# A change to a kernel

A Trainium2 kernel in Tile for eight cores. Each change is traced through the code before it is run; then its result is given, and at the end why.

## The inputs

From the reference program:

~~~python
kernel_name = 'mk_xattn_ffn_d1_seqx_r2_be86ed'
~~~

The reference program's inputs, by name, type and shape, before any split over the cores:

~~~text
x: bfloat16 [2, 2048, 512]
ctx_1024: bfloat16 [2, 77, 512]
mask_Bx1x1xS2_ff1: bfloat16 [2, 1, 1, 77]
L0_xattn_wq: bfloat16 [512, 512]
L0_xattn_bq: bfloat16 [512]
L0_xattn_wk: bfloat16 [512, 512]
L0_xattn_bk: bfloat16 [512]
L0_xattn_wv: bfloat16 [512, 512]
L0_xattn_bv: bfloat16 [512]
L0_xattn_wo: bfloat16 [512, 512]
L0_xattn_bo: bfloat16 [512]
L0_ffn_w_q: bfloat16 [512, 2048]
L0_ffn_bn_gamma: bfloat16 [2048]
L0_ffn_bn_beta: bfloat16 [2048]
L0_ffn_keys: bfloat16 [8, 128, 2, 128]
L0_ffn_down_embed: bfloat16 [16384, 512]
L0_ffn_up_embed: bfloat16 [16384, 512]
~~~

## The kernel

This version passes the check below.

~~~python
import concourse.bass as bass
import concourse.tile as tile
from concourse import mybir
F32 = mybir.dt.float32
F32R = mybir.dt.float32r
BF = mybir.dt.bfloat16
U16 = mybir.dt.uint16
U32 = mybir.dt.uint32
ALU = mybir.AluOpType
ACT = mybir.ActivationFunctionType
AX = mybir.AxisListType
GROUPS = [list(range(8))]
def input_shard_spec():
    return {
        "x": ("core_a", ("core_b", "hbm"), None),
        "ctx_1024": ("core_a", None, None),
        "mask_Bx1x1xS2_ff1": ("core_a", None, None, None),
    }
def kernel(tc, ins, outs):
    nc = tc.nc
    x_d = ins["x"][0]
    ctx_d = ins["ctx_1024"][0]
    mask_d = ins["mask_Bx1x1xS2_ff1"]
    wd_d, wu_d = ins["L0_ffn_down_embed"], ins["L0_ffn_up_embed"]
    out = outs[0]
    NT, H, S2 = 4, 16, 77
    from contextlib import ExitStack
    with ExitStack() as st:
        cp = st.enter_context(tc.sbuf_pool(name="const", bufs=1))
        wk = st.enter_context(tc.sbuf_pool(name="work", bufs=2))
        ps = st.enter_context(tc.psum_pool(name="ps", bufs=1))
        fr = ExitStack()
        qp = fr.enter_context(tc.sbuf_pool(name="qpool", bufs=1))
        ast = ExitStack()
        ap = ast.enter_context(tc.sbuf_pool(name="attn", bufs=1))
        def psA(shape, dt=F32):
            return ps.tile(shape, dt, name="psA", tag="psA", bufs=4)
        def psB(shape, dt=F32):
            return ps.tile(shape, dt, name="psB", tag="psB", bufs=2)
        nc.scalar.preload_act_table_set("natural_log_exp_and_others")
        x_sb = cp.tile([128, NT, 512], BF, name="x_sb")
        xv = x_d.rearrange("(j p) d -> p j d", p=128)
        nc.sync.dma_start(out=x_sb[:, 0:2, :], in_=xv[:, 0:2, :])
        ctx_sb = ap.tile([S2, 512], BF, name="ctx_sb")
        nc.scalar.dma_start(out=ctx_sb[:], in_=ctx_d)
        nc.sync.dma_start(out=x_sb[:, 2:4, :], in_=xv[:, 2:4, :])
        W = {}
        for n, e in (("wk", nc.scalar), ("wq", nc.sync), ("wv", nc.sync), ("wo", nc.sync)):
            W[n] = ap.tile([128, 4, 512], BF, name=n)
            e.dma_start(out=W[n][:], in_=ins["L0_xattn_" + n].rearrange("(k p) e -> p k e", p=128))
        rows = ap.tile([40, 128], BF, name="rows")
        nc.gpsimd.dma_start(out=rows[32:36, :], in_=ins["L0_xattn_bq"].rearrange("(e p) -> e p", p=128))
        nc.gpsimd.dma_start(out=rows[36:40, :], in_=ins["L0_xattn_bk"].rearrange("(e p) -> e p", p=128))
        nc.gpsimd.dma_start(out=rows[0:16, :], in_=ins["L0_ffn_bn_gamma"].rearrange("(e p) -> e p", p=128))
        nc.gpsimd.dma_start(out=rows[16:32, :], in_=ins["L0_ffn_bn_beta"].rearrange("(e p) -> e p", p=128))
        brow = ap.tile([1, 2, 512], BF, name="brow")
        nc.scalar.dma_start(out=brow[:, 0, :], in_=ins["L0_xattn_bv"][None, :])
        nc.scalar.dma_start(out=brow[:, 1, :], in_=ins["L0_xattn_bo"][None, :])
        mrep = ap.tile([128, S2], BF, name="mrep")
        nc.scalar.dma_start(out=mrep[:], in_=mask_d[0, 0, 0, :].partition_broadcast(128))
        mcol = ap.tile([S2, 1], BF, name="mcol")
        with nc.allow_non_contiguous_dma("mask column"):
            nc.scalar.dma_start(out=mcol[:], in_=mask_d[0, 0, 0, :].unsqueeze(1))
        wqb = ap.tile([128, 4, 2048], BF, name="wqb")
        wq_v = ins["L0_ffn_w_q"].rearrange("(k p) e -> p k e", p=128)
        for k in range(4):
            nc.sync.dma_start(out=wqb[:, k, :], in_=wq_v[:, k, :])
        keys_sb = ap.tile([128, 8, 256], BF, name="keys_sb")
        nc.sync.dma_start(out=keys_sb[:], in_=ins["L0_ffn_keys"].rearrange("h k p d -> k h (p d)"))
        ident = cp.tile([128, 128], BF, name="ident")
        nc.gpsimd.memset(ident[:], 1.0)
        nc.gpsimd.affine_select(out=ident[:], in_=ident[:], pattern=[[-1, 128]], compare_op=ALU.is_equal, fill=0.0, base=0, channel_multiplier=1)
        ones = cp.tile([128, 128], BF, name="ones")
        nc.vector.memset(ones[:], 1.0)
        epst = cp.tile([128, 1], F32, name="epst")
        nc.vector.memset(epst[:], 1e-5)
        iota8 = cp.tile([128, 8], F32, name="iota8")
        nc.gpsimd.iota(iota8[:], pattern=[[1, 8]], base=0, channel_multiplier=0, allow_small_or_imprecise_dtypes=True)
        nm = ap.tile([128, NT, 128], BF, name="nm")
        nc.gpsimd.memset(nm[:], 0.0)
        identf = cp.tile([128, 128], F32, name="identf")
        nc.gpsimd.tensor_copy(identf[:], ident[:])
        selc = ap.tile([128, 4], F32, name="selc")
        nc.vector.tensor_reduce(selc[:], ident[:].rearrange("p (q g) -> p g q", g=32)[:, 0:4, :], axis=AX.X, op=ALU.add)
        sel = ap.tile([128, 4, S2], BF, name="sel")
        nc.vector.tensor_copy(sel[:], selc[:].unsqueeze(2).to_broadcast([128, 4, S2]))
        def ln_stats(mv, j, xin):
            st6 = wk.tile([128, 6], F32, name="st6", bufs=4)
            nc.vector.bn_stats(st6[:], xin)
            nc.vector.bn_aggr(mv[:, j, :], st6[:])
        def ln_rstd(rs, mv):
            nc.scalar.activation(rs, mv, ACT.Ln, bias=epst[:])
            nc.scalar.activation(rs, rs, ACT.Exp, scale=-0.5)
        mv1 = ap.tile([128, NT, 2], F32, name="mv1")
        rs1 = ap.tile([128, NT], F32, name="rs1")
        xnT = ap.tile([128, 4, 512], BF, name="xnT")
        for jj in range(2):
            for j in (2 * jj, 2 * jj + 1):
                ln_stats(mv1, j, x_sb[:, j, :])
            ln_rstd(rs1[:, 2 * jj:2 * jj + 2], mv1[:, 2 * jj:2 * jj + 2, 1])
            for j in (2 * jj, 2 * jj + 1):
                xn = wk.tile([128, 512], BF, name="xn")
                nc.vector.tensor_scalar(xn[:], x_sb[:, j, :], mv1[:, j, 0:1], rs1[:, j:j + 1], ALU.subtract, ALU.mult)
                pt = psB([128, 4, 128], BF)
                for k in range(4):
                    nc.tensor.transpose(pt[:, k, :], xn[:, k * 128:(k + 1) * 128], ident[:])
                (nc.vector.tensor_copy if j % 2 else nc.scalar.copy)(xnT[:, :, j * 128:(j + 1) * 128], pt[:])
        colT = cp.tile([128, 40], F32, name="colT")
        pg = psB([128, 40], BF)
        nc.tensor.transpose(pg[:], rows[:], ident[:40, :40])
        nc.vector.tensor_copy(colT[:], pg[:])
        SC = 32.0 ** -0.5
        nc.vector.tensor_scalar(colT[:, 32:36], colT[:, 32:36], SC, None, ALU.mult)
        mb = ap.tile([128, S2], BF, name="mb")
        nc.vector.tensor_scalar(mb[:], mrep[:], 1.0, 1.0e9, ALU.subtract, ALU.mult)
        mcb = ap.tile([S2, 1], BF, name="mcb")
        nc.vector.tensor_scalar(mcb[:], mcol[:], 1.0, 1.0e9, ALU.subtract, ALU.mult)
        mcf = ap.tile([S2, 1], F32, name="mcf")
        nc.vector.tensor_copy(mcf[:], mcb[:])
        ctxT = ap.tile([128, 4, S2], BF, name="ctxT")
        pt = psB([128, 4, S2 + 1], BF)
        for k in range(4):
            nc.tensor.transpose(pt[:, k, :S2], ctx_sb[:, k * 128:(k + 1) * 128], ident[:S2, :S2])
        nc.vector.tensor_copy(ctxT[:], pt[:, :, :S2])
        kT = ap.tile([128, 4, S2], BF, name="kT")
        for m in range(4):
            pk = psB([128, S2])
            for k in range(4):
                nc.tensor.matmul(pk[:], W["wk"][:, k, m * 128:(m + 1) * 128], ctxT[:, k, :], start=(k == 0), stop=(k == 3))
            nc.vector.tensor_scalar(kT[:, m, :], pk[:], colT[:, 36 + m:37 + m], None, ALU.add)
        qT = ap.tile([128, 4, 512], BF, name="qT")
        for m in range(4):
            pq = psA([128, 512])
            for k in range(4):
                nc.tensor.matmul(pq[:], W["wq"][:, k, m * 128:(m + 1) * 128], xnT[:, k, :], start=(k == 0), stop=(k == 3))
            nc.scalar.activation(qT[:, m, :], pq[:], ACT.Identity, scale=SC, bias=colT[:, 32 + m:33 + m])
        nmT = ap.tile([128, 512], BF, name="nmT")
        for j in range(NT):
            for q in range(4):
                pq = psA([128, 4, S2])
                r = slice(32 * q, 32 * q + 32)
                nc.tensor.matmul(pq[:], ones[32 * q:32 * q + 1, :], mb[32 * q:32 * q + 1, :].unsqueeze(1).to_broadcast([1, 4, S2]), start=True, stop=False)
                for g in range(4):
                    nc.tensor.matmul(pq[:, g, :], qT[r, g, j * 128:(j + 1) * 128], kT[r, g, :], start=False, stop=(g == 3))
                nc.vector.tensor_reduce(nm[:, j, 32 * q:32 * q + 4], pq[:], axis=AX.X, op=ALU.max, negate=True)
            pt = psB([128, 128], BF)
            nc.tensor.transpose(pt[:], nm[:, j, :], ident[:])
            nc.scalar.copy(nmT[:, j * 128:(j + 1) * 128], pt[:])
        v_sb = ap.tile([S2, 512], BF, name="v_sb")
        pv = psB([S2, 512])
        for k in range(4):
            nc.tensor.matmul(pv[:], ctxT[:, k, :], W["wv"][:, k, :], start=(k == 0), stop=False)
        nc.tensor.matmul(pv[:], ones[0:1, :S2], brow[:, 0, :], start=False, stop=True)
        nc.scalar.copy(v_sb[:], pv[:])
        aT = ap.tile([S2, H, 512], BF, name="aT")
        cT = ap.tile([128, 4, 512], BF, name="cT")
        for g in range(4):
            pss = [psA([S2, 512]) for q in range(4)]
            for q in range(4):
                r = slice(32 * q, 32 * q + 32)
                nc.tensor.matmul(pss[q][:], kT[r, g, :], qT[r, g, :], start=True, stop=False)
            for q in range(4):
                r = slice(32 * q, 32 * q + 32)
                nc.tensor.matmul(pss[q][:], sel[r, g, :], nmT[r, :], start=False, stop=True)
            for q in range(4):
                nc.scalar.activation(aT[:, 4 * g + q, :], pss[q][:], ACT.Exp, bias=mcf[:])
        for g in range(4):
            pc, pz = psB([128, 512]), psB([128, 512])
            for q in range(4):
                h = 4 * g + q
                nc.tensor.matmul(pz[32 * q:32 * q + 32, :], ones[:S2, :32], aT[:, h, :], start=True, stop=True)
            for q in range(4):
                h = 4 * g + q
                nc.tensor.matmul(pc[32 * q:32 * q + 32, :], v_sb[:, h * 32:h * 32 + 32], aT[:, h, :], start=True, stop=True)
            rz = wk.tile([128, 512], F32, name="rz")
            nc.vector.reciprocal(rz[:], pz[:])
            nc.vector.tensor_tensor(cT[:, g, :], pc[:], rz[:], ALU.mult)
        wqf = qp.tile([128, 4, 2048], F32R, name="wqf")
        for k in range(4):
            nc.gpsimd.tensor_copy(wqf[:, k, :], wqb[:, k, :])
        keysT = qp.tile([128, 16, 128], F32R, name="keysT")
        for p in range(2):
            for hh in range(2):
                pt = psB([128, 4, 128], BF)
                for h in range(4):
                    nc.tensor.transpose(pt[:, h, :], keys_sb[:, hh * 4 + h, p * 128:(p + 1) * 128], ident[:])
                nc.vector.tensor_copy(keysT[:, p * 8 + hh * 4:p * 8 + hh * 4 + 4, :], pt[:])
        x1 = cp.tile([128, NT, 512], F32, name="x1")
        x2 = cp.tile([128, NT, 512], BF, name="x2")
        x2T = cp.tile([128, 4, 512], F32R, name="x2T")
        mv2 = cp.tile([128, NT, 2], F32, name="mv2")
        rs2 = cp.tile([128, NT], F32, name="rs2")
        pos = []
        for j in range(NT):
            po = psA([128, 512])
            pos.append(po)
            nc.tensor.matmul(po[:], ident[:], x_sb[:, j, :], start=True, stop=False)
            nc.tensor.matmul(po[:], ones[0:1, :], brow[:, 1, :], start=False, stop=False)
            for k in range(4):
                nc.tensor.matmul(po[:], cT[:, k, j * 128:(j + 1) * 128], W["wo"][:, k, :], start=False, stop=(k == 3))
            ln_stats(mv2, j, po[:])
        for jj in range(2):
            ln_rstd(rs2[:, 2 * jj:2 * jj + 2], mv2[:, 2 * jj:2 * jj + 2, 1])
            for j in (2 * jj, 2 * jj + 1):
                x2f = wk.tile([128, 512], F32, name="x2f")
                nc.vector.tensor_scalar(x2f[:], pos[j][:], mv2[:, j, 0:1], rs2[:, j:j + 1], ALU.subtract, ALU.mult)
                nc.scalar.copy(x1[:, j, :], pos[j][:])
                pt = psB([128, 4, 128])
                for k in range(4):
                    nc.tensor.transpose(pt[:, k, :], x2f[:, k * 128:(k + 1) * 128], identf[:])
                (nc.vector.tensor_copy if j % 2 else nc.scalar.copy)(x2T[:, :, j * 128:(j + 1) * 128], pt[:])
                nc.gpsimd.tensor_copy(x2[:, j, :], x2f[:])
        ast.close()
        q2 = qp.tile([128, 16, 512], F32R, name="q2")
        bnA = cp.tile([128, 16], F32, name="bnA")
        bnB = cp.tile([128, 16], F32, name="bnB")
        halves = [list(range(4)) + list(range(8, 12)), list(range(4, 8)) + list(range(12, 16))]
        allsts = []
        for hh in range(2):
            stats = cp.tile([128, 8, 6], F32, name="stats%d" % hh)
            allst = cp.tile([128, 8, 48], F32, name="allst%d" % hh)
            for i, e in enumerate(halves[hh]):
                pq = psA([128, 512])
                for k in range(4):
                    nc.tensor.matmul(pq[:], wqf[:, k, e * 128:(e + 1) * 128], x2T[:, k, :], start=(k == 0), stop=(k == 3))
                nc.vector.bn_stats(stats[:, i, :], pq[:])
                nc.scalar.copy(q2[:, e, :], pq[:])
            with tc.collective(replica_groups=GROUPS, shared_outs=[allst[:]], sems=1) as cc:
                (recv,) = cc.sems
                cc.remote_dma_broadcast_einops(allst[:], stats[:].rearrange("p e s -> p (e s)"), remote_sem=recv, repeat="R p f -> S p R f")
                cc.wait_inc(recv, 16, acquire=[allst[:]])
            allsts.append(allst)
        for hh in range(2):
            av = allsts[hh][:].rearrange("p r (e o s) -> p e r o s", o=2, s=3)
            tm = wk.tile([128, 8, 8, 2], F32, name="tm")
            t2 = wk.tile([128, 8, 8, 2], F32, name="t2")
            s1 = wk.tile([128, 8], F32, name="s1")
            s2 = wk.tile([128, 8], F32, name="s2")
            mm = wk.tile([128, 8], F32, name="mm")
            nc.vector.tensor_copy(tm[:], av[:, :, :, :, 1])
            nc.vector.tensor_copy(t2[:], av[:, :, :, :, 2])
            nc.vector.tensor_reduce(s1[:], tm[:], axis=AX.XY, op=ALU.add)
            nc.vector.tensor_tensor(tm[:], tm[:], tm[:], ALU.mult)
            nc.vector.scalar_tensor_tensor(t2[:].rearrange("p e r o -> p (e r o)"), tm[:].rearrange("p e r o -> p (e r o)"), 256.0, t2[:].rearrange("p e r o -> p (e r o)"), ALU.mult, ALU.add)
            nc.vector.tensor_reduce(s2[:], t2[:], axis=AX.XY, op=ALU.add)
            nc.vector.tensor_scalar(s1[:], s1[:], 1.0 / 16, None, ALU.mult)
            nc.vector.tensor_tensor(mm[:], s1[:], s1[:], ALU.mult)
            nc.vector.scalar_tensor_tensor(s2[:], s2[:], 1.0 / 4096, mm[:], ALU.mult, ALU.subtract)
            for p in range(2):
                sl = slice(p * 8 + hh * 4, p * 8 + hh * 4 + 4)
                v4 = slice(p * 4, p * 4 + 4)
                ln_rstd(bnA[:, sl], s2[:, v4])
                nc.vector.tensor_tensor(bnA[:, sl], bnA[:, sl], colT[:, sl], ALU.mult)
                nc.vector.tensor_tensor(bnB[:, sl], s1[:, v4], bnA[:, sl], ALU.mult)
                nc.vector.tensor_tensor(bnB[:, sl], colT[:, 16 + p * 8 + hh * 4:16 + p * 8 + hh * 4 + 4], bnB[:, sl], ALU.subtract)
            for i, e in enumerate(halves[hh]):
                if i % 2:
                    nc.vector.tensor_scalar(q2[:, e, :], q2[:, e, :], bnA[:, e:e + 1], bnB[:, e:e + 1], ALU.mult, ALU.add)
                else:
                    nc.scalar.activation(q2[:, e, :], q2[:, e, :], ACT.Identity, bias=bnB[:, e:e + 1], scale=bnA[:, e:e + 1])
        idx_all = cp.tile([128, NT, 64], U32, name="idx_all")
        wgt = cp.tile([128, NT, 64], F32, name="wgt")
        def topk(j, hh):
            m8 = wk.tile([128, 2, 4, 8], F32, name="m8")
            i8 = wk.tile([128, 2, 4, 8], U16, name="i8")
            for p in range(2):
                pq = psA([128, 4, 128])
                for h in range(4):
                    e = p * 8 + hh * 4 + h
                    nc.tensor.matmul(pq[:, h, :], q2[:, e, j * 128:(j + 1) * 128], keysT[:, e, :], start=True, stop=True)
                for h in range(4):
                    nc.vector.max(m8[:, p, h, :], pq[:, h, :])
                    nc.vector.max_index(i8[:, p, h, :], m8[:, p, h, :], pq[:, h, :])
            if8 = wk.tile([128, 2, 4, 8], F32, name="if8")
            nc.vector.tensor_copy(if8[:], i8[:])
            asc = wk.tile([128, 4, 8, 8], F32, name="asc")
            nc.vector.tensor_tensor(asc[:], m8[:, 0].unsqueeze(3).to_broadcast([128, 4, 8, 8]),
                                    m8[:, 1].unsqueeze(2).to_broadcast([128, 4, 8, 8]), ALU.add)
            s8 = wk.tile([128, 4, 8], F32, name="s8")
            p8 = wk.tile([128, 32], U16, name="p8")
            for h in range(4):
                av = asc[:, h].rearrange("p i j -> p (i j)")
                nc.vector.max(s8[:, h, :], av)
                nc.vector.max_index(p8[:, h * 8:h * 8 + 8], s8[:, h, :], av)
            pij = wk.tile([128, 2, 32], U16, name="pij")
            nc.vector.tensor_scalar(pij[:, 0, :], p8[:], 3, None, ALU.logical_shift_right)
            nc.vector.tensor_scalar(pij[:, 1, :], p8[:], 7, None, ALU.bitwise_and)
            pf = wk.tile([128, 2, 32], F32, name="pf")
            nc.vector.tensor_copy(pf[:], pij[:])
            eq = wk.tile([128, 64, 8], F32, name="eq")
            nc.vector.tensor_tensor(eq[:], pf[:].rearrange("p i s -> p (i s)").unsqueeze(2).to_broadcast([128, 64, 8]),
                                    iota8[:].unsqueeze(1).to_broadcast([128, 64, 8]), ALU.is_equal)
            eqv = eq[:].rearrange("p (h s) k -> p h s k", s=8)
            nc.vector.tensor_tensor(eqv, eqv, if8[:].rearrange("p i h k -> p (i h) k").unsqueeze(2).to_broadcast([128, 8, 8, 8]), ALU.mult)
            sl = wk.tile([128, 2, 32], F32, name="sl")
            nc.vector.tensor_reduce(sl[:].rearrange("p i s -> p (i s)"), eq[:], axis=AX.X, op=ALU.add)
            nc.vector.scalar_tensor_tensor(idx_all[:, j, hh * 32:hh * 32 + 32], sl[:, 0, :], 128.0, sl[:, 1, :], ALU.mult, ALU.add)
            th = wk.tile([128, 4, 8], F32, name="th")
            t3 = wk.tile([128, 4, 8], F32, name="t3")
            nc.vector.tensor_tensor(th[:], s8[:], s8[:, :, 0:1].to_broadcast([128, 4, 8]), ALU.subtract)
            nc.scalar.activation(th[:], th[:], ACT.Tanh, scale=0.5)
            nc.vector.tensor_scalar(t3[:], th[:], -1.0, 1.0, ALU.mult, ALU.add)
            nc.vector.reciprocal(t3[:], t3[:])
            nc.vector.scalar_tensor_tensor(th[:], th[:], 1.0, t3[:], ALU.add, ALU.mult)
            ssum = wk.tile([128, 4], F32, name="ssum")
            nc.vector.tensor_reduce(ssum[:], th[:], axis=AX.X, op=ALU.add)
            nc.vector.reciprocal(ssum[:], ssum[:])
            nc.vector.tensor_tensor(wgt[:, j, hh * 32:hh * 32 + 32].rearrange("p (h k) -> p h k", k=8), th[:], ssum[:].unsqueeze(2).to_broadcast([128, 4, 8]), ALU.mult)
        for j in range(NT):
            for hh in range(2):
                topk(j, hh)
        fr.close()
        gp = st.enter_context(tc.sbuf_pool(name="gath", bufs=6))
        o_sb = cp.tile([128, NT, 512], BF, name="o_sb")
        GS = 16
        for j in range(NT):
            acc = ps.tile([128, 512], F32, name="acc", tag="acc", bufs=2)
            for s0 in range(0, 64, GS):
                hv = wk.tile([128, GS], F32, name="hv")
                for k in range(GS):
                    g = gp.tile([128, 512], BF, name="gd")
                    nc.gpsimd.indirect_dma_start(out=g[:], out_offset=None, in_=wd_d[:, :], in_offset=bass.IndirectOffsetOnAxis(ap=idx_all[:, j, s0 + k:s0 + k + 1], axis=0))
                    scr = gp.tile([128, 512], BF, name="scr", bufs=2)
                    nc.vector.scalar_tensor_tensor(scr[:], g[:], 1.0, x2[:, j, :], ALU.mult, ALU.mult, accum_out=hv[:, k:k + 1])
                av_ = wk.tile([128, GS], F32, name="av_")
                nc.scalar.activation(av_[:], hv[:], ACT.Gelu_apprx_tanh)
                nc.vector.tensor_tensor(av_[:], av_[:], wgt[:, j, s0:s0 + GS], ALU.mult)
                for k in range(GS):
                    g = gp.tile([128, 512], BF, name="gu", bufs=GS + 4)
                    nc.gpsimd.indirect_dma_start(out=g[:], out_offset=None, in_=wu_d[:, :], in_offset=bass.IndirectOffsetOnAxis(ap=idx_all[:, j, s0 + k:s0 + k + 1], axis=0))
                    dg = gp.tile([128, 128], BF, name="dg")
                    nc.vector.tensor_scalar(dg[:], ident[:], av_[:, k:k + 1], None, ALU.mult)
                    nc.tensor.matmul(acc[:], dg[:], g[:], start=(s0 + k == 0), stop=(s0 + k == 63))
            nc.vector.tensor_tensor(o_sb[:, j, :], acc[:], x1[:, j, :], ALU.add)
        every = gp.tile([128, 8, NT * 512], BF, name="every", bufs=1)
        with tc.collective(replica_groups=GROUPS, shared_outs=[every[:]], sems=1) as cc:
            (recv,) = cc.sems
            cc.remote_dma_broadcast_einops(every[:], o_sb[:].rearrange("p j d -> p (j d)"), remote_sem=recv, repeat="R p f -> S p R f")
            cc.wait_inc(recv, 16, acquire=[every[:]])
        for a in range(2):
            nc.sync.dma_start(out=out[a].rearrange("(r j p) d -> p (r j) d", j=NT, p=128),
                              in_=every[:, a * 4:a * 4 + 4, :].rearrange("p r (j d) -> p (r j) d", d=512))
~~~

## The check

Each version is built for the chip and then run in the instruction-level simulator with its race detector on. The run must end, and the outputs must be finite and agree with the reference within bounds. A version can fail by a data race, a semaphore race, a deadlock, NaN or inf, wrong values, a read of memory that it has not written, or a refusal by the build. The simulator fills memory that was never written with NaN and refuses most reads of bytes that still belong to an earlier tile. Tile gives a tile its slot at its first write; tiles of one tag take their slots in the order in which the code first writes them, while other ready work may be reordered; a deadlock over slots is found when the kernel is built. The race detector takes semaphore waits and drains, with what follows from them, as order. Queue order serves between TensorE's matmuls and transposes, except in the row-tile case below; on another engine it does not order a compute instruction's write after an earlier compute instruction's read, whatever the distance. It also counts as data races, when nothing orders them, two engines on one PSUM bank and 32-partition quadrant, reads included; two matmuls from different row tiles of one tiling mode into one bank and quadrant; and two Pool instructions in which different Q7 cores both read or both write the same 16 partitions, the cores being counted from each operand's start partition. A wait on an engine's compute instruction covers its earlier compute instructions. Most reads of SBUF or PSUM bytes last written under another tensor's name are refused, padding included.

## Change 1, to the kernel above

~~~diff
--- before.py
+++ after.py
@@ -24,17 +24,39 @@
     wd_d, wu_d = ins["L0_ffn_down_embed"], ins["L0_ffn_up_embed"]
     out = outs[0]
     NT, H, S2 = 4, 16, 77
+    ND = 320
+    HSLOT = 18
     from contextlib import ExitStack
     with ExitStack() as st:
         cp = st.enter_context(tc.sbuf_pool(name="const", bufs=1))
         wk = st.enter_context(tc.sbuf_pool(name="work", bufs=2))
         ps = st.enter_context(tc.psum_pool(name="ps", bufs=1))
-        fr = ExitStack()
-        qp = fr.enter_context(tc.sbuf_pool(name="qpool", bufs=1))
-        ast = ExitStack()
-        ap = ast.enter_context(tc.sbuf_pool(name="attn", bufs=1))
+        big = st.enter_context(tc.sbuf_pool(name="big", bufs=1))
+        class At:
+            def __init__(self, start, end):
+                self.o, self.end = start, end
+            def tile(self, shape, dt, name, **kw):
+                n = 1
+                for v in shape[1:]:
+                    n *= v
+                n = -(-n * {BF: 2, U16: 2}.get(dt, 4) // 32) * 32
+                t = big.tile(shape, dt, name=name, tag=name, offset=self.o)
+                self.o += n
+                assert self.o <= self.end, (name, self.o, self.end)
+                return t
+        GEND = 128 * ND * 2
+        HEND = GEND + 65 * 1024
+        SOFF = GEND + HSLOT * 4 * ND * 2
+        qp = At(0, GEND)
+        ap = At(GEND, HEND)
+        at0 = At(GEND, GEND + 32768)
+        ap.o = GEND + 32768
+        cnt = [0, 0]
         def psA(shape, dt=F32):
-            return ps.tile(shape, dt, name="psA", tag="psA", bufs=4)
+            cnt[0] += 1
+            if cnt[0] % 5 < 3:
+                return ps.tile(shape, dt, name="psA", tag="psA", bufs=3)
+            return ps.tile(shape, dt, name="psG", tag="psG", bufs=2)
         def psB(shape, dt=F32):
             return ps.tile(shape, dt, name="psB", tag="psB", bufs=2)
         nc.scalar.preload_act_table_set("natural_log_exp_and_others")
@@ -45,8 +67,10 @@
         nc.scalar.dma_start(out=ctx_sb[:], in_=ctx_d)
         nc.sync.dma_start(out=x_sb[:, 2:4, :], in_=xv[:, 2:4, :])
         W = {}
+        rzo = ap.o
+        ap.o += 8192
         for n, e in (("wk", nc.scalar), ("wq", nc.sync), ("wv", nc.sync), ("wo", nc.sync)):
-            W[n] = ap.tile([128, 4, 512], BF, name=n)
+            W[n] = (ap if n == "wo" else at0).tile([128, 4, 512], BF, name=n)
             e.dma_start(out=W[n][:], in_=ins["L0_xattn_" + n].rearrange("(k p) e -> p k e", p=128))
         rows = ap.tile([40, 128], BF, name="rows")
         nc.gpsimd.dma_start(out=rows[32:36, :], in_=ins["L0_xattn_bq"].rearrange("(e p) -> e p", p=128))
@@ -61,7 +85,13 @@
         mcol = ap.tile([S2, 1], BF, name="mcol")
         with nc.allow_non_contiguous_dma("mask column"):
             nc.scalar.dma_start(out=mcol[:], in_=mask_d[0, 0, 0, :].unsqueeze(1))
-        wqb = ap.tile([128, 4, 2048], BF, name="wqb")
+        dn_own = qp.tile([128, 16, 512], BF, name="dn_own")
+        dT_own = qp.tile([128, 16, 4, 128], BF, name="dT_own")
+        wqf = qp.tile([128, 4, 2048], F32R, name="wqf")
+        qlate = At(qp.o, GEND)
+        pid = nc.sync.partition_id()
+        nc.sync.dma_start(out=dn_own[:], in_=wd_d[bass.ds(pid * 2048, 2048), :].rearrange("(i p) d -> p i d", p=128))
+        wqb = qp.tile([128, 4, 2048], BF, name="wqb")
         wq_v = ins["L0_ffn_w_q"].rearrange("(k p) e -> p k e", p=128)
         for k in range(4):
             nc.sync.dma_start(out=wqb[:, k, :], in_=wq_v[:, k, :])
@@ -93,7 +123,7 @@
             nc.scalar.activation(rs, rs, ACT.Exp, scale=-0.5)
         mv1 = ap.tile([128, NT, 2], F32, name="mv1")
         rs1 = ap.tile([128, NT], F32, name="rs1")
-        xnT = ap.tile([128, 4, 512], BF, name="xnT")
+        xnT = at0.tile([128, 4, 512], BF, name="xnT")
         for jj in range(2):
             for j in (2 * jj, 2 * jj + 1):
                 ln_stats(mv1, j, x_sb[:, j, :])
@@ -152,7 +182,7 @@
             nc.tensor.matmul(pv[:], ctxT[:, k, :], W["wv"][:, k, :], start=(k == 0), stop=False)
         nc.tensor.matmul(pv[:], ones[0:1, :S2], brow[:, 0, :], start=False, stop=True)
         nc.scalar.copy(v_sb[:], pv[:])
-        aT = ap.tile([S2, H, 512], BF, name="aT")
+        aT = at0.tile([S2, H, 512], BF, name="aT")
         cT = ap.tile([128, 4, 512], BF, name="cT")
         for g in range(4):
             pss = [psA([S2, 512]) for q in range(4)]
@@ -172,22 +202,35 @@
             for q in range(4):
                 h = 4 * g + q
                 nc.tensor.matmul(pc[32 * q:32 * q + 32, :], v_sb[:, h * 32:h * 32 + 32], aT[:, h, :], start=True, stop=True)
-            rz = wk.tile([128, 512], F32, name="rz")
-            nc.vector.reciprocal(rz[:], pz[:])
+            rz = big.tile([128, 512], F32, name="rz%d" % g, tag="rz%d" % g, offset=rzo + 2048 * g)
+            nc.scalar.activation(rz[:], pz[:], ACT.Ln)
+            nc.scalar.activation(rz[:], rz[:], ACT.Exp, scale=-1.0)
             nc.vector.tensor_tensor(cT[:, g, :], pc[:], rz[:], ALU.mult)
-        wqf = qp.tile([128, 4, 2048], F32R, name="wqf")
+        dT_all = nc.dram_tensor("dT_all", [4, 8, 128, 2048], BF)
+        for i in range(0, 16, 2):
+            pt = psB([128, 2, 4, 128], BF)
+            for ii in range(2):
+                for k in range(4):
+                    nc.tensor.transpose(pt[:, ii, k, :], dn_own[:, i + ii, k * 128:(k + 1) * 128], ident[:])
+            (nc.vector.tensor_copy if i % 4 else nc.scalar.copy)(dT_own[:, i:i + 2, :, :], pt[:])
+        for c in range(4):
+            with tc.collective(replica_groups=GROUPS, shared_outs=[dT_all[c]], sems=1, stream="dT") as cc:
+                (recv,) = cc.sems
+                cc.remote_dma_broadcast_einops(dT_all[c], dT_own[:, 4 * c:4 * c + 4, :, :].rearrange("p i k e -> p (i k e)"), remote_sem=recv, repeat="R p f -> S R p f")
+                cc.wait_inc(recv, 16, acquire=[dT_all[c]])
         for k in range(4):
             nc.gpsimd.tensor_copy(wqf[:, k, :], wqb[:, k, :])
-        keysT = qp.tile([128, 16, 128], F32R, name="keysT")
+        keysT = qlate.tile([128, 16, 128], F32R, name="keysT")
         for p in range(2):
             for hh in range(2):
                 pt = psB([128, 4, 128], BF)
                 for h in range(4):
                     nc.tensor.transpose(pt[:, h, :], keys_sb[:, hh * 4 + h, p * 128:(p + 1) * 128], ident[:])
                 nc.vector.tensor_copy(keysT[:, p * 8 + hh * 4:p * 8 + hh * 4 + 4, :], pt[:])
-        x1 = cp.tile([128, NT, 512], F32, name="x1")
-        x2 = cp.tile([128, NT, 512], BF, name="x2")
-        x2T = cp.tile([128, 4, 512], F32R, name="x2T")
+        x1 = cp.tile([128, NT, 512], BF, name="x1")
+        x2g = cp.tile([128, 2, 512], BF, name="x2g")
+        x2T = qlate.tile([128, 4, 512], F32R, name="x2T")
+        x2Tb = cp.tile([128, 4, ND], BF, name="x2Tb")
         mv2 = cp.tile([128, NT, 2], F32, name="mv2")
         rs2 = cp.tile([128, NT], F32, name="rs2")
         pos = []
@@ -202,16 +245,21 @@
         for jj in range(2):
             ln_rstd(rs2[:, 2 * jj:2 * jj + 2], mv2[:, 2 * jj:2 * jj + 2, 1])
             for j in (2 * jj, 2 * jj + 1):
-                x2f = wk.tile([128, 512], F32, name="x2f")
+                x2f = big.tile([128, 512], F32, name="x2f%d" % j, tag="x2f%d" % j, offset=rzo + 2048 * j)
                 nc.vector.tensor_scalar(x2f[:], pos[j][:], mv2[:, j, 0:1], rs2[:, j:j + 1], ALU.subtract, ALU.mult)
                 nc.scalar.copy(x1[:, j, :], pos[j][:])
                 pt = psB([128, 4, 128])
                 for k in range(4):
                     nc.tensor.transpose(pt[:, k, :], x2f[:, k * 128:(k + 1) * 128], identf[:])
                 (nc.vector.tensor_copy if j % 2 else nc.scalar.copy)(x2T[:, :, j * 128:(j + 1) * 128], pt[:])
-                nc.gpsimd.tensor_copy(x2[:, j, :], x2f[:])
-        ast.close()
-        q2 = qp.tile([128, 16, 512], F32R, name="q2")
+                if j == 0:
+                    nc.gpsimd.tensor_copy(x2g[:, 0, :], x2f[:])
+                if j == 1:
+                    nc.gpsimd.tensor_copy(x2g[64:128, 1, :], x2f[64:128, :])
+                    nc.sync.dma_start(out=x2g[0:64, 1, :], in_=x2g[64:128, 1, :])
+        nc.gpsimd.tensor_copy(x2Tb[:, :, 0:64], x2T[:, :, 128:192])
+        nc.gpsimd.tensor_copy(x2Tb[:, :, 64:320], x2T[:, :, 256:512])
+        q2 = big.tile([128, 16, 512], F32R, name="q2", tag="q2", offset=GEND)
         bnA = cp.tile([128, 16], F32, name="bnA")
         bnB = cp.tile([128, 16], F32, name="bnB")
         halves = [list(range(4)) + list(range(8, 12)), list(range(4, 8)) + list(range(12, 16))]
@@ -258,8 +306,8 @@
                     nc.vector.tensor_scalar(q2[:, e, :], q2[:, e, :], bnA[:, e:e + 1], bnB[:, e:e + 1], ALU.mult, ALU.add)
                 else:
                     nc.scalar.activation(q2[:, e, :], q2[:, e, :], ACT.Identity, bias=bnB[:, e:e + 1], scale=bnA[:, e:e + 1])
-        idx_all = cp.tile([128, NT, 64], U32, name="idx_all")
-        wgt = cp.tile([128, NT, 64], F32, name="wgt")
+        idx_all = cp.tile([128, 2, 64], U32, name="idx_all")
+        dups = [cp.tile([128, 3, 128], F32, name="dup%d" % j) for j in range(NT)]
         def topk(j, hh):
             m8 = wk.tile([128, 2, 4, 8], F32, name="m8")
             i8 = wk.tile([128, 2, 4, 8], U16, name="i8")
@@ -292,9 +340,10 @@
                                     iota8[:].unsqueeze(1).to_broadcast([128, 64, 8]), ALU.is_equal)
             eqv = eq[:].rearrange("p (h s) k -> p h s k", s=8)
             nc.vector.tensor_tensor(eqv, eqv, if8[:].rearrange("p i h k -> p (i h) k").unsqueeze(2).to_broadcast([128, 8, 8, 8]), ALU.mult)
-            sl = wk.tile([128, 2, 32], F32, name="sl")
-            nc.vector.tensor_reduce(sl[:].rearrange("p i s -> p (i s)"), eq[:], axis=AX.X, op=ALU.add)
-            nc.vector.scalar_tensor_tensor(idx_all[:, j, hh * 32:hh * 32 + 32], sl[:, 0, :], 128.0, sl[:, 1, :], ALU.mult, ALU.add)
+            dp = dups[j]
+            nc.vector.tensor_reduce(dp[:, 0:2, hh * 32:hh * 32 + 32], eq[:].rearrange("p (i s) k -> p i s k", i=2), axis=AX.X, op=ALU.add)
+            if j < 2:
+                nc.vector.scalar_tensor_tensor(idx_all[:, j, hh * 32:hh * 32 + 32], dp[:, 0, hh * 32:hh * 32 + 32], 128.0, dp[:, 1, hh * 32:hh * 32 + 32], ALU.mult, ALU.add)
             th = wk.tile([128, 4, 8], F32, name="th")
             t3 = wk.tile([128, 4, 8], F32, name="t3")
             nc.vector.tensor_tensor(th[:], s8[:], s8[:, :, 0:1].to_broadcast([128, 4, 8]), ALU.subtract)
@@ -305,34 +354,119 @@
             ssum = wk.tile([128, 4], F32, name="ssum")
             nc.vector.tensor_reduce(ssum[:], th[:], axis=AX.X, op=ALU.add)
             nc.vector.reciprocal(ssum[:], ssum[:])
-            nc.vector.tensor_tensor(wgt[:, j, hh * 32:hh * 32 + 32].rearrange("p (h k) -> p h k", k=8), th[:], ssum[:].unsqueeze(2).to_broadcast([128, 4, 8]), ALU.mult)
-        for j in range(NT):
+            nc.vector.tensor_tensor(dp[:, 2, hh * 32:hh * 32 + 32].rearrange("p (h k) -> p h k", k=8), th[:], ssum[:].unsqueeze(2).to_broadcast([128, 4, 8]), ALU.mult)
+        gp = st.enter_context(tc.sbuf_pool(name="gath", bufs=4))
+        o_sb = x_sb
+        identz = cp.tile([128, 128], BF, name="identz")
+        nc.vector.memset(identz[:], 0.0)
+        nc.vector.tensor_tensor(identz[:, 64:128], ident[:, 0:64], ident[:, 64:128], ALU.add)
+        GS = 8
+        def gather(acc, idx, gates, x2t, idm, s0, n, first, last):
+            hv = wk.tile([128, n], F32, name="hv")
+            for k in range(n):
+                g = gp.tile([128, 512], BF, name="gd")
+                nc.gpsimd.indirect_dma_start(out=g[:], out_offset=None, in_=wd_d[:, :], in_offset=bass.IndirectOffsetOnAxis(ap=idx[:, s0 + k:s0 + k + 1], axis=0))
+                scr = gp.tile([128, 512], BF, name="scr", bufs=2)
+                nc.vector.scalar_tensor_tensor(scr[:], g[:], 1.0, x2t, ALU.mult, ALU.mult, accum_out=hv[:, k:k + 1])
+            av_ = wk.tile([128, n], F32, name="av_")
+            nc.scalar.activation(av_[:], hv[:], ACT.Gelu_apprx_tanh)
+            nc.vector.tensor_tensor(av_[:], av_[:], gates[:, s0:s0 + n], ALU.mult)
+            for k in range(n):
+                g = gp.tile([128, 512], BF, name="gu", bufs=6)
+                nc.gpsimd.indirect_dma_start(out=g[:], out_offset=None, in_=wu_d[:, :], in_offset=bass.IndirectOffsetOnAxis(ap=idx[:, s0 + k:s0 + k + 1], axis=0))
+                dg = gp.tile([128, 128], BF, name="dg")
+                nc.vector.tensor_scalar(dg[:], idm[:], av_[:, k:k + 1], None, ALU.mult)
+                nc.tensor.matmul(acc[:], dg[:], g[:], start=(first and k == 0), stop=(last and k == n - 1))
+        acc0 = ps.tile([128, 512], F32, name="acc", tag="acc", bufs=1)
+        for hh in range(2):
+            topk(0, hh)
+            for s0 in range(hh * 32, hh * 32 + 32, GS):
+                gather(acc0, idx_all[:, 0, :], dups[0][:, 2, :], x2g[:, 0, :], ident, s0, GS, s0 == 0, s0 + GS == 64)
+        nc.vector.tensor_tensor(o_sb[:, 0, :], acc0[:], x1[:, 0, :], ALU.add)
+        iota128 = cp.tile([128, 128], BF, name="iota128")
+        nc.gpsimd.iota(iota128[:], pattern=[[1, 128]], base=0, channel_multiplier=0, allow_small_or_imprecise_dtypes=True)
+        G = big.tile([128, 128, ND], BF, name="G", tag="G", offset=0)
+        oh = st.enter_context(tc.sbuf_pool(name="oneh", bufs=2))
+        def gate(j, nt, t0):
+            dp = dups[j]
+            nc.vector.tensor_copy(dp[:, :, 64:128], dp[:, :, 0:64])
+            pt = psB([128, 3, 128])
+            for i in range(3):
+                nc.tensor.transpose(pt[:, i, :], dp[:, i, :], identf[:])
+            S = oh.tile([128, 3, 64], F32, name="S")
+            hn = nt // 2
+            nc.vector.tensor_copy(S[0:64, :, :hn], pt[0:64, :, 0:hn])
+            nc.vector.tensor_copy(S[64:128, :, :hn], pt[64:128, :, hn:nt])
+            for p0 in range(0, hn, 4):
+                U = oh.tile([128, 4, 128], BF, name="U")
+                V = oh.tile([128, 4, 128], BF, name="V")
+                for p in range(4):
+                    nc.vector.tensor_scalar(U[:, p, :], iota128[:], S[:, 0, p0 + p:p0 + p + 1], None, ALU.is_equal)
+                    nc.vector.tensor_scalar(V[:, p, :], iota128[:], S[:, 1, p0 + p:p0 + p + 1], S[:, 2, p0 + p:p0 + p + 1], ALU.is_equal, ALU.mult)
+                pgs = [ps.tile([128, 4, 128], F32, name="psG", tag="psG", bufs=2) for a in range(2)]
+                for p in range(4):
+                    for a in range(2):
+                        r = slice(64 * a, 64 * a + 64)
+                        nc.tensor.matmul(pgs[a][:, p, :], V[r, p, :], U[r, p, :], start=True, stop=True)
+                for a in range(2):
+                    t = t0 + a * hn + p0
+                    nc.scalar.copy(G[:, :, t:t + 4].rearrange("p x t -> p t x"), pgs[a][:])
+        for hh in range(2):
+            topk(1, hh)
+        idxr = cp.tile([128, 32], U32, name="idxr")
+        gater = cp.tile([128, 32], F32, name="gater")
+        nc.sync.dma_start(out=idxr[0:64, :], in_=idx_all[64:128, 1, 0:32])
+        nc.sync.dma_start(out=gater[0:64, :], in_=dups[1][64:128, 2, 0:32])
+        nc.vector.tensor_copy(idxr[64:128, :], idx_all[64:128, 1, 32:64])
+        nc.vector.tensor_copy(gater[64:128, :], dups[1][64:128, 2, 32:64])
+        acc1 = ps.tile([128, 512], F32, name="acc", tag="acc", bufs=1)
+        for s0 in range(0, 32, GS):
+            gather(acc1, idxr, gater, x2g[:, 1, :], identz, s0, GS, s0 == 0, s0 + GS == 32)
+        nc.vector.tensor_tensor(o_sb[64:128, 1, :], acc1[64:128, :], x1[64:128, 1, :], ALU.add)
+        gate(1, 64, 0)
+        for j in (2, 3):
             for hh in range(2):
                 topk(j, hh)
-        fr.close()
-        gp = st.enter_context(tc.sbuf_pool(name="gath", bufs=6))
-        o_sb = cp.tile([128, NT, 512], BF, name="o_sb")
-        GS = 16
-        for j in range(NT):
-            acc = ps.tile([128, 512], F32, name="acc", tag="acc", bufs=2)
-            for s0 in range(0, 64, GS):
-                hv = wk.tile([128, GS], F32, name="hv")
-                for k in range(GS):
-                    g = gp.tile([128, 512], BF, name="gd")
-                    nc.gpsimd.indirect_dma_start(out=g[:], out_offset=None, in_=wd_d[:, :], in_offset=bass.IndirectOffsetOnAxis(ap=idx_all[:, j, s0 + k:s0 + k + 1], axis=0))
-                    scr = gp.tile([128, 512], BF, name="scr", bufs=2)
-                    nc.vector.scalar_tensor_tensor(scr[:], g[:], 1.0, x2[:, j, :], ALU.mult, ALU.mult, accum_out=hv[:, k:k + 1])
-                av_ = wk.tile([128, GS], F32, name="av_")
-                nc.scalar.activation(av_[:], hv[:], ACT.Gelu_apprx_tanh)
-                nc.vector.tensor_tensor(av_[:], av_[:], wgt[:, j, s0:s0 + GS], ALU.mult)
-                for k in range(GS):
-                    g = gp.tile([128, 512], BF, name="gu", bufs=GS + 4)
-                    nc.gpsimd.indirect_dma_start(out=g[:], out_offset=None, in_=wu_d[:, :], in_offset=bass.IndirectOffsetOnAxis(ap=idx_all[:, j, s0 + k:s0 + k + 1], axis=0))
-                    dg = gp.tile([128, 128], BF, name="dg")
-                    nc.vector.tensor_scalar(dg[:], ident[:], av_[:, k:k + 1], None, ALU.mult)
-                    nc.tensor.matmul(acc[:], dg[:], g[:], start=(s0 + k == 0), stop=(s0 + k == 63))
-            nc.vector.tensor_tensor(o_sb[:, j, :], acc[:], x1[:, j, :], ALU.add)
-        every = gp.tile([128, 8, NT * 512], BF, name="every", bufs=1)
+            gate(j, 128, 64 + (j - 2) * 128)
+        chunks = [(c, r) for c in range(4) for r in range(8)]
+        Hc = {}
+        def hidden(i):
+            c, r = chunks[i]
+            dT = big.tile([128, 4, 4, 128], BF, name="dT%d" % i, tag="dT%d" % i, offset=SOFF + 4096 * (i % 2))
+            nc.sync.dma_start(out=dT[:].rearrange("p i k e -> p (i k e)"), in_=dT_all[c, r])
+            slot = i % HSLOT
+            h = big.tile([128, 4, ND], BF, name="H%d" % i, tag="H%d" % i, offset=GEND + slot * 4 * ND * 2)
+            for il in range(4):
+                ph = psB([128, ND])
+                for k in range(4):
+                    nc.tensor.matmul(ph[:], dT[:, il, k, :], x2Tb[:, k, :], start=(k == 0), stop=(k == 3))
+                nc.scalar.activation(h[:, il, :], ph[:], ACT.Gelu_apprx_tanh)
+            Hc[i] = h
+        for i in range(HSLOT):
+            hidden(i)
+        accs = [ps.tile([128, ND], F32, name="psA", tag="psA", bufs=3) for m in range(3)]
+        accs.append(ps.tile([128, ND], F32, name="psG", tag="psG", bufs=2))
+        for i in range(32):
+            c, r = chunks[i]
+            ix0 = r * 16 + c * 4
+            up = big.tile([128, 4, 512], BF, name="up%d" % i, tag="up%d" % i, offset=SOFF + 8192 + 4096 * (i % 2))
+            nc.sync.dma_start(out=up[:], in_=wu_d[ix0 * 128:(ix0 + 4) * 128, :].rearrange("(i p) d -> p i d", p=128))
+            h = Hc[i]
+            nc.vector.tensor_tensor(h[:], h[:], G[:, ix0:ix0 + 4, :], ALU.mult)
+            for il in range(4):
+                for m in range(4):
+                    nc.tensor.matmul(accs[m][:], up[:, il, m * 128:(m + 1) * 128], h[:, il, :], start=(i == 0 and il == 0), stop=(i == 31 and il == 3))
+            if i + HSLOT < 32:
+                hidden(i + HSLOT)
+        oT = big.tile([128, 4, ND], F32, name="oT", tag="oT", offset=0)
+        for m in range(4):
+            (nc.vector.tensor_copy if m % 2 else nc.scalar.copy)(oT[:, m, :], accs[m][:])
+        for j, t0, nt in ((1, 0, 64), (2, 64, 128), (3, 192, 128)):
+            pt = psB([128, 4, 128])
+            for m in range(4):
+                nc.tensor.transpose(pt[:nt, m, :], oT[:, m, t0:t0 + nt], identf[:])
+            nc.vector.tensor_tensor(o_sb[:nt, j, :], pt[:nt].rearrange("p m d -> p (m d)"), x1[:nt, j, :], ALU.add)
+        every = big.tile([128, 8, NT * 512], BF, name="every", tag="every", offset=GEND)
         with tc.collective(replica_groups=GROUPS, shared_outs=[every[:]], sems=1) as cc:
             (recv,) = cc.sems
             cc.remote_dma_broadcast_einops(every[:], o_sb[:].rearrange("p j d -> p (j d)"), remote_sem=recv, repeat="R p f -> S p R f")
~~~

### Trace

1. The diff, hunk by hunk.
 - Pools: `qpool` and `attn` are replaced by one pool `big`, with explicit byte offsets from `At`; `psA` becomes tags `psA` (3) and `psG` (2), chosen by `cnt`.
 - Weights: `wk`, `wq`, `wv` go to `at0`, `wo` to `ap`; 8192 bytes are kept at `rzo`.
 - New `dn_own`, `dT_own`; `wqf` moves up, `wqb` joins `qp`, `qlate` starts after `wqf`.
 - `xnT`, `aT` go to `at0`; `rz` comes from Ln and Exp.
 - `dT_all` in DRAM, filled by four collectives; `keysT` and `x2T` go to `qlate`.
 - `x1` becomes BF; `x2g`, `x2Tb` are new; `x2f` sits at `rzo`; `q2` at `GEND`.
 - `topk` writes `dups`, and `idx_all` only for j < 2.
 - The tail: gather for tile 0 and half of tile 1, `G` at offset 0, `gate`, `hidden`, dense up-projection, `oT`, `every` at `GEND`.

2. PSUM count. psA 3 + psG 2 + psB 2 + acc 1 = 8 banks, exactly the eight that the Trainium skill's PSUM page gives. `cnt % 5` gives psA for 1, 2, 0 and psG for 3, 4. Four consecutive calls, as in `pss`, use at most three psA and two psG, so all four fit at once, each in its own bank. That closes for attention, row tiles included.

3. `big` in bytes. `GEND` = 128·320·2 = 81920. `qp`: `dn_own` 0–16384, `dT_own` –32768, `wqf` –65536, `wqb` –81920. `qlate` starts at 65536: `keysT` 65536–73728, `x2T` 73728–81920. `at0` 81920–114688: three weights and `xnT` take 16384, `aT` another 16384, an exact fit. `ap`: `ctx_sb` to 115712, `rzo` region to 123904, `wo` to 128000, then the small tiles and `cT` ending at 148096, below `HEND` 148480. `SOFF` = 81920 + 46080 = 128000; the dT and up slots end at 144384. The asserts pass.

4. Total space. `big` is about 148480; const about 25100, work about 13700, gath 13312, oneh 5632: about 206200 against about 208 KiB usable. More than 5 KiB remains.

5. Do the early overlays close? `keysT` and `x2T` cover `wqb`, whose last reader is the `wqf` copy, written earlier in the code. `q2` covers the weights, `xnT` and `aT`, whose last readers are the attention matmuls. `x2f` covers `rz`, last read by the `cT` product. Each later writer follows the earlier tile's last reader, so each release can come.

6. Gather of tile 1. `x2g[0:64,1]` is copied by DMA from rows 64:128; `idxr` and `gater` take slots 0–31 on rows 0–63 and 32–63 on rows 64–127. `identz[p, 64+c]` is 1 for p = c and p = 64 + c, so both halves add into row 64 + c. `start` at s0 = 0, `stop` at s0 = 24. The values hold, and every row is written before its read.

7. `gate` values. `S` partitions 0–63 hold tokens 0..hn, 64–127 the rest; `V` comes from the low index, `U` from the high, giving G[low, high, token], which matches `up` rows (ix0+il)·128 + p. The two row groups write different tiles `pgs[0]` and `pgs[1]`. The arithmetic closes.

8. `G` itself. `big.tile([128, 128, ND], ..., offset=0)` spans 0–81920, so it covers `wqf`, `keysT` and `x2T`. Are all three finished at its first write? That write is `nc.scalar.copy(G[:, :, t:t + 4]...)` in `gate(1, 64, 0)`. `wqf` and `x2T` are finished: the q2 matmuls and the `x2Tb` copies come before. `keysT` is read in `topk` by `nc.tensor.matmul(pq[:, h, :], q2[:, e, ...], keysT[:, e, :], ...)`. The code runs `gate(1, 64, 0)` first and only then
 `for j in (2, 3): for hh in range(2): topk(j, hh)`.
So `keysT` has readers after the first write of `G`, and each copy, spanning all x at a 640-byte step, also lands in 65536–73728.

9. Can reordering rescue it by running `topk(2)` and `topk(3)` ahead of the `G` copy? `G` gets its place only when `keysT` is released, after its last reader in `topk(3, 1)`. Count the psA() calls: 4 for qT, 16 for nm, 16 for pss, 4 for po, 16 for q2 make 56; topk(0) and topk(1) bring 64. topk(2,0) takes 65 and 66, both psA. topk(2,1) takes 67 (psA) and 68, and 68 % 5 = 3, so tag `psG`. Call 69, in topk(3,0), is `psG` too.
 `gate(1, 64, 0)` has hn = 32, so p0 = 0, 4, ..., 28: eight pairs, 16 psG tiles, all written in code before call 68. Pair 0 fills both psG slots and is released only by its copies into `G`. Tiles of one tag are first written in code order, so call 68 comes after all sixteen.

10. The cycle: the copy of pair 0 into `G` waits for `keysT` to be released; that waits for the matmuls of topk(2,1) p = 1; those wait for a psG slot; both slots are held by pair 0 until that copy. Nothing else releases them. `gate(2)` and `gate(3)` lie further behind the same copy. The cycle is independent of timing.

11. The rest, briefly. `hidden(i + 18)` reuses H slot i after chunk i's matmuls in the code; dT and up alternate two slots with earlier readers ahead. `accs` holds 3 psA and 1 psG, and `hidden` uses psB, so those do not block. `oT` covers `G` after its last product; `every` covers finished H slots. The expert order r·16 + c·4 agrees with `dT_all[c, r]`. No other fault shows.

12. Weighing. The overlay of `G` on the still needed `keysT` is certain on every schedule. Had the allocator let `G` in early, the reads of `keysT` would have met `G`'s bytes instead; with slots given at first write after release, the wait cycle is met first, at build. The forecast is a deadlock over `keysT`'s bytes and the psG slots.

Verdict before the run: it deadlocks (chance of passing: 4 in 100).

### Result

The version deadlocked.

~~~text
concourse.bass_interp.DeadlockException: Deadlock detected!
Tile up2_4254 (needed by I-4255, InstDMACopy from kernel.py::453) is waiting for a slot of tag 'up2' (without tag= or offset=, a tile's tag is its name) of pool 'big' (bufs=1); live tiles on the bytes of that tag's free slots: up0_4162.
Tile up3_4300 (needed by I-4301, InstDMACopy from kernel.py::453) is waiting for a slot of tag 'up3' (without tag= or offset=, a tile's tag is its name) of pool 'big' (bufs=1); live tiles on the bytes of that tag's free slots: up1_4208.
Tile dT2_3726 (needed by I-3727, InstDMACopy from kernel.py::436) is waiting for a slot of tag 'dT2' (without tag= or offset=, a tile's tag is its name) of pool 'big' (bufs=1); live tiles on the bytes of that tag's free slots: dT0_3672.
Tile dT3_3753 (needed by I-3754, InstDMACopy from kernel.py::436) is waiting for a slot of tag 'dT3' (without tag= or offset=, a tile's tag is its name) of pool 'big' (bufs=1); live tiles on the bytes of that tag's free slots: dT1_3699.
Tile G_1950 (needed by I-2548, InstTensorCopy from kernel.py::413) is waiting for a slot of tag 'G' (without tag= or offset=, a tile's tag is its name) of pool 'big' (bufs=1); live tiles on the bytes of that tag's free slots: keysT_637.
Tile psG_2560 (needed by I-2562, InstMatmult from kernel.py::410) is waiting for a slot of tag 'psG' (without tag= or offset=, a tile's tag is its name) of pool 'ps' (bufs=2); all of that tag's slots are held by psG_2538, psG_2539.
Tile U_2594 (needed by I-2596, InstTensorScalarPtr from kernel.py::404) is waiting for a slot of tag 'U' (without tag= or offset=, a tile's tag is its name) of pool 'oneh' (bufs=2); all of that tag's slots are held by U_2550, U_2572.
Tile V_2595 (needed by I-2597, InstTensorScalarPtr from kernel.py::405) is waiting for a slot of tag 'V' (without tag= or offset=, a tile's tag is its name) of pool 'oneh' (bufs=2); all of that tag's slots are held by V_2551, V_2573.
[cut]
~~~

## Trying a fix

Steps 8 to 10 found it: `G_1950` waits for `keysT_637`, and `psG_2560` for `psG_2538` and `psG_2539`. Repair: every `topk` before the first `gate`. The check's Pool rule also counts the `x2g[64:128, 1, :]` copy beside full-height Pool copies as a race when nothing orders them: partitions 64–79 change cores. VectorE takes it.

~~~diff
--- before.py
+++ after.py
@@ -256,5 +256,5 @@
                     nc.gpsimd.tensor_copy(x2g[:, 0, :], x2f[:])
                 if j == 1:
-                    nc.gpsimd.tensor_copy(x2g[64:128, 1, :], x2f[64:128, :])
+                    nc.vector.tensor_copy(x2g[64:128, 1, :], x2f[64:128, :])
                     nc.sync.dma_start(out=x2g[0:64, 1, :], in_=x2g[64:128, 1, :])
         nc.gpsimd.tensor_copy(x2Tb[:, :, 0:64], x2T[:, :, 128:192])
@@ -424,8 +424,9 @@
             gather(acc1, idxr, gater, x2g[:, 1, :], identz, s0, GS, s0 == 0, s0 + GS == 32)
         nc.vector.tensor_tensor(o_sb[64:128, 1, :], acc1[64:128, :], x1[64:128, 1, :], ALU.add)
-        gate(1, 64, 0)
         for j in (2, 3):
             for hh in range(2):
                 topk(j, hh)
+        gate(1, 64, 0)
+        for j in (2, 3):
             gate(j, 128, 64 + (j - 2) * 128)
         chunks = [(c, r) for c in range(4) for r in range(8)]
~~~

With all `topk` calls first, `keysT` loses its last reader before `G` is written, and calls 68 and 69 take their psG slots ahead of the gate pairs. Each `dups[j]` is a tile of its own, so holding three of them costs no space, and the psA/psG sequence is unchanged. The H, dT and up overlays keep their order. The remaining risk is a fault in the collectives or the dense tail that the build stop hid. Chance of passing: 72 in 100.

The patched version passed the check.

The pass confirms that running the remaining `topk` calls before the first `gate` cures the deadlock; the patched version was not run on a chip. It gives up the interleaving of `gate(1, 64, 0)` and `gate(2)` with later `topk` calls. The Pool part of the patch was a precaution: no message reported a Pool race.

## Why change 1 failed

The check's text and the messages give the rule: a tile takes its bytes at its first write, once earlier tiles there are released, and tiles of one tag are first written in code order. An explicit offset therefore makes every later reader of a covered tile a condition for the new one. Before the change, `keysT` lay in `qpool`, which `fr.close()` closed only after all the `topk` calls, and nothing was laid over it while they ran.

On a chip. The build stops while the instructions are being ordered, so no program exists and nothing reaches a chip.

The trace in hindsight. The forecast was right. Step 8 decided it by finding that `keysT` still has readers after the first write of `G`; steps 9 and 10 closed the ring through `psG`. The recounts agree: `GEND` 81920, 56 `psA()` calls before `topk`, 64 before `topk(2, 0)`, call 68 on `psG`, eight pairs in `gate(1, 64, 0)`. The result settles that step 9's reordering does not rescue the build. The pass shows no further fault in the patched version. Step 11's "No other fault shows" did not weigh the Pool copy to `x2g[64:128, 1, :]`: its cores are counted from partition 64, so core 0 takes partitions 64 to 79, which core 4 takes in the full-height copies to `x2g[:, 0, :]` and `x2Tb`; by the check's rule that is a race only when nothing orders these copies. The build stopped before any such race could be judged, and the patch moved the copy to another engine.

To carry over. When a change lays a new tile over the bytes of older ones by explicit offset, list every reader of each covered tile that the code places after the new tile's first write, and check whether a shared tag's code order keeps those readers from running first.
